# A change to a kernel

A Trainium2 kernel in Tile for eight cores. Each change is traced through the code before it is run; then its result is given, and at the end why.

## The inputs

From the reference program:

~~~python
kernel_name = 'mk_prb_d1_jaxref_r8_249ffe'
~~~

The reference program's inputs, by name, type and shape, before any split over the cores:

~~~text
L0_attn_u: bfloat16 [2, 2048, 128]
L0_attn_in_proj_w: bfloat16 [642, 128]
L0_attn_conv_w: bfloat16 [384, 1, 4]
L0_attn_conv_b: bfloat16 [384]
L0_attn_dt_bias: bfloat16 [2]
L0_attn_A_log: bfloat16 [2]
L0_attn_D_param: bfloat16 [2]
L0_attn_norm_w: bfloat16 [256]
L0_attn_out_proj_w: bfloat16 [128, 256]
L0_ffn_gate_w: bfloat16 [8, 128]
L0_ffn_w1: bfloat16 [8, 341, 128]
L0_ffn_w2: bfloat16 [8, 341, 128]
L0_ffn_w3: bfloat16 [8, 128, 341]
~~~

## The kernel

This version passes the check below.

~~~python
import contextlib
import numpy as np
import concourse.bass as bass
from concourse import mybir
BF = mybir.dt.bfloat16
F32 = mybir.dt.float32
ACT = mybir.ActivationFunctionType
ALU = mybir.AluOpType
ALL = ("core_a", "core_b", "hbm")
GROUPS = [list(range(8))]
M3 = (113, 113, 115)
CAP = 64
BUFS = {"m": 1, "h": 4, "acc0": 1, "acc1": 1, "acc2": 1}
def input_shard_spec():
    return {
        "L0_ffn_w1": (ALL, None, None),
        "L0_ffn_w2": (ALL, None, None),
        "L0_ffn_w3": (ALL, None, None),
    }
def core_table():
    t = np.zeros((8, 128, 8), np.float32)
    for r in range(8):
        j = r % 4
        t[r, :, 0] = 1.0 if j > 0 else 0.0
        t[r, :, 1] = 1.0 if j > 0 else 0.0
        t[r, :, 2] = 1.0 if j > 1 else 0.0
        t[r, :, 3] = 1.0 if j > 2 else 0.0
        t[r, :, 4] = 1.0 - t[r, :, 2]
        t[r, :, 5] = 1.0 - t[r, :, 3]
    return t
def kernel(tc, ins, outs):
    nc = tc.nc
    pe, dve, act, pool, sp = nc.tensor, nc.vector, nc.scalar, nc.gpsimd, nc.sync
    u = ins["L0_attn_u"].rearrange("b l d -> (b l) d")
    ins = {k: (v[tuple(slice(None) for _ in v.shape)]) for k, v in ins.items()}
    win = ins["L0_attn_in_proj_w"]
    pid = nc.partition_id()
    table = nc.inline_tensor(core_table(), name="core_table")
    AP = bass.AP
    with (
        tc.sbuf_pool(name="sb", bufs=1) as sb,
        tc.sbuf_pool(name="rot", bufs=3) as rot,
        tc.psum_pool(name="ps", bufs=1) as ps,
        contextlib.ExitStack() as stack,
    ):
        walls = [sb.tile([128, 8, 2 * m + 128], BF, name=f"wall{j}") for j, m in enumerate(M3)]
        sall = sb.tile([128, 8, 130], BF, name="sall")
        bigs = [sb.tile([128, 8, 256], BF, name=f"big{h}") for h in range(2)]
        cc = stack.enter_context(tc.collective(replica_groups=GROUPS, shared_outs=[t[:] for t in (*walls, sall, *bigs)], sems=6))
        ET = mybir.EngineType
        stack.enter_context(tc.manual_schedule(engines={ET.Activation, ET.Pool, ET.PE, ET.DVE, ET.SP}))
        incs = []
        def send(k, dst, src):
            incs.append(cc.remote_dma_broadcast_einops(dst[:], src, remote_sem=cc.sems[k], repeat="R p f -> S p R f"))
        def arrived(k, dst):
            cc.wait_inc(cc.sems[k], incs[k], acquire=[dst[:]])
        def bank(name, tag="m"):
            return ps.tile([128, 512], F32, name=name, tag=tag, bufs=BUFS[tag])
        def bankb(name, tag="m"):
            return ps.tile([128, 1024], BF, name=name, tag=tag, bufs=BUFS[tag])
        def bcast_row(ap1d, n):
            return ap1d.unsqueeze(0).broadcast_to([128, n])
        alog = sb.tile([128, 2], BF, name="alog")
        act.dma_start(out=alog[:], in_=bcast_row(ins["L0_attn_A_log"], 2))
        wx = sb.tile([128, 3, 128], BF, name="wx")
        act.dma_start(out=wx[:], in_=win[256:640, :].rearrange("(p j) c -> p j c", j=3))
        us = sb.tile([128, 5, 128], BF, name="us")
        pool.memset(us[:, 4, :], 0.0)
        dg = sb.tile([10, 128], BF, name="dg")
        pool.dma_start(out=dg[2:10, :], in_=ins["L0_ffn_gate_w"][:, :])
        pool.dma_start(out=dg[0:2, :], in_=win[640:642, :])
        dtb = sb.tile([128, 2], BF, name="dtb")
        act.dma_start(out=dtb[:], in_=bcast_row(ins["L0_attn_dt_bias"], 2))
        onesb = sb.tile([128, 512], BF, name="onesb")
        dve.memset(onesb[:], 1.0)
        sp.dma_start(out=us[:, 0:4, :].rearrange("p (h j) c -> p h (j c)", h=2), in_=u[bass.ds(pid * 512, 512), :].rearrange("(h p j) c -> p h (j c)", h=2, j=2))
        sp.dma_start(out=us[0:3, 4, :], in_=u[bass.ds(((pid + 7) % 8) * 512 + 509, 3), :])
        wz = sb.tile([128, 2, 128], BF, name="wz")
        w1n = sb.tile([115, 3, 128], BF, name="w1n")
        w2n = sb.tile([115, 3, 128], BF, name="w2n")
        w3n = sb.tile([128, 341], BF, name="w3n")
        for dst, src in ((w1n, ins["L0_ffn_w1"]), (w2n, ins["L0_ffn_w2"])):
            win3 = AP(tensor=src.tensor, offset=src.offset, ap=[[128, 115], [113 * 128, 3], [1, 128]])
            sp.dma_start(out=dst[:], in_=win3)
        sp.dma_start(out=w3n[:], in_=ins["L0_ffn_w3"][0, :, :])
        tab = sb.tile([128, 8], F32, name="tab")
        sp.dma_start(out=tab[:], in_=table[bass.ds(pid, 1), :, :].rearrange("o p k -> p (o k)"))
        dpar = sb.tile([128, 2], BF, name="dpar")
        sp.dma_start(out=dpar[:], in_=bcast_row(ins["L0_attn_D_param"], 2))
        nw = sb.tile([128, 2], BF, name="nw")
        sp.dma_start(out=nw[:], in_=ins["L0_attn_norm_w"].rearrange("(h p) -> p h", p=128))
        cw = sb.tile([128, 384, 4], BF, name="cw")
        sp.dma_start(out=cw[:].rearrange("p o k -> p (o k)"), in_=ins["L0_attn_conv_w"].rearrange("o a k -> (o a k)").unsqueeze(0).broadcast_to([128, 1536]))
        wo = sb.tile([128, 256], BF, name="wo")
        sp.dma_start(out=wo[:], in_=ins["L0_attn_out_proj_w"][:, :])
        cbr = sb.tile([128, 384], BF, name="cbr")
        dve.memset(cbr[:], 0.0)
        sp.dma_start(out=cbr[0:1, :], in_=ins["L0_attn_conv_b"].unsqueeze(0))
        sp.dma_start(out=wz[:], in_=win[0:256, :].rearrange("(p j) c -> p j c", j=2))
        cbc = sb.tile([128, 1], BF, name="cbc")
        for h in range(2):
            sp.dma_start(out=cbc[h * 64:(h + 1) * 64, :], in_=ins["L0_attn_conv_b"][320:384].unsqueeze(1))
        onesf = sb.tile([128, 128], F32, name="onesf")
        dve.memset(onesf[:], 1.0)
        epst = sb.tile([128, 1], F32, name="epst")
        dve.memset(epst[:], 1e-5)
        identb = sb.tile([128, 128], BF, name="identb")
        pool.affine_select(out=identb[:], in_=onesb[:, 0:128], pattern=[[1, 128]], compare_op=ALU.is_equal, fill=0.0, base=0, channel_multiplier=-1)
        identf = sb.tile([128, 128], F32, name="identf")
        pool.affine_select(out=identf[:], in_=onesf[:], pattern=[[1, 128]], compare_op=ALU.is_equal, fill=0.0, base=0, channel_multiplier=-1)
        upf = sb.tile([128, 128], F32, name="upf")
        pool.affine_select(out=upf[:], in_=onesf[:], pattern=[[1, 128]], compare_op=ALU.is_ge, fill=0.0, base=0, channel_multiplier=-1)
        wss = [sb.tile([128, 2 * m + 128], BF, name=f"ws{j}") for j, m in enumerate(M3)]
        for j, m in enumerate(M3):
            pool.memset(wss[j][96:128, 2 * m:2 * m + 128], 0.0)
        upb = sb.tile([128, 128], BF, name="upb")
        pool.affine_select(out=upb[:], in_=onesb[:, 0:128], pattern=[[1, 128]], compare_op=ALU.is_ge, fill=0.0, base=0, channel_multiplier=-1)
        iob = sb.tile([128, 128, 8], BF, name="iob")
        pool.iota(iob[:], pattern=[[1, 128], [0, 8]], base=1, channel_multiplier=0, allow_small_or_imprecise_dtypes=True)
        iota = sb.tile([128, 8], F32, name="iota")
        pool.iota(iota[:], pattern=[[1, 8]], base=0, channel_multiplier=0, allow_small_or_imprecise_dtypes=True)
        DI = sb.tile([128, 2, 128], BF, name="DI")
        for h in range(2):
            pool.tensor_tensor(out=DI[:, h, :], in0=identb[:], in1=dpar[:, h:h + 1].broadcast_to([128, 128]), op=ALU.mult)
        nw16 = sb.tile([128, 2], F32, name="nw16")
        pool.tensor_scalar(out=nw16[:], in0=nw[:], scalar1=16.0, scalar2=None, op0=ALU.mult)
        def warmup(n, tag="acc0"):
            warm = bank("warm", tag)
            for _ in range(n):
                pe.matmul(warm[:], lhsT=onesb[:, 0:128], rhs=onesb[:], start=True, stop=True)
        warmup(7)
        aneg = sb.tile([128, 2], F32, name="aneg")
        act.activation(out=aneg[:], in_=alog[:], func=ACT.Exp)
        wxT = sb.tile([128, 384], BF, name="wxT")
        wT = sb.tile([128, 4, 384], BF, name="wT")
        pwx = bankb("pwx", "h")
        for j in range(3):
            pe.transpose(pwx[:, j * 128:(j + 1) * 128], wx[:, j, :], identb[:])
        ptd = bankb("ptd", "acc1")
        dgT = sb.tile([128, 10], BF, name="dgT")
        ptu = bankb("ptu")
        for i in range(4):
            pe.transpose(ptu[:, i * 128:(i + 1) * 128], us[:, i, :], identb[:])
        uT = sb.tile([128, 512], BF, name="uT")
        unused = sb.tile([128, 1], F32, name="unused")
        act.activation(out=unused[:], in_=epst[:], func=ACT.Sqrt)
        dve.tensor_scalar(out=aneg[:], in0=aneg[:], scalar1=-1.0, scalar2=None, op0=ALU.mult)
        st6 = sb.tile([128, 5, 6], F32, name="st6")
        mv = sb.tile([128, 5, 2], F32, name="mv")
        for i in range(5):
            dve.bn_stats(st6[:, i, :], us[:, i, :])
        for i in range(5):
            dve.bn_aggr(mv[:, i, :], st6[:, i, :])
        rstd = sb.tile([128, 5], F32, name="rstd")
        pe.transpose(ptd[:, 0:10], dg[:, :], identb[0:10, 0:10])
        act.copy(wxT[:].rearrange("c (p j) -> c j p", j=3), pwx[:, 0:384].rearrange("c (j p) -> c j p", j=3))
        act.copy(uT[:], ptu[:, 0:512])
        act.copy(dgT[:], ptd[:, 0:10])
        act.activation(out=rstd[:], in_=mv[:, :, 1], func=ACT.Sqrt, bias=epst[:])
        act.activation(out=unused[:], in_=epst[:], func=ACT.Softplus)
        def expert_T(j):
            m = M3[j]
            pt = ps.tile([128, 384], BF, name=f"ptf{j}", tag=("m", "h", "acc0")[j], bufs=BUFS[("m", "h", "acc0")[j]])
            pe.transpose(pt[:, 0:m], w1n[0:m, j, :], identb[0:m, 0:m])
            pe.transpose(pt[:, 128:128 + m], w2n[0:m, j, :], identb[0:m, 0:m])
            pe.transpose(pt[0:m, 256:384], w3n[:, j * 113:j * 113 + m], identb[:])
            src = pt[:, 0:256].rearrange("p (a b) -> p a b", a=2)[:, :, 0:m]
            act.copy(wss[j][:, 0:2 * m].rearrange("p (a b) -> p a b", a=2), src)
            act.copy(wss[j][0:m, 2 * m:2 * m + 128], pt[0:m, 256:384])
        dve.reciprocal(out=rstd[:], in_=rstd[:])
        pg = bank("pg", "acc1")
        pgv = pg[:, 0:40].rearrange("p (i e) -> p i e", i=4)
        for i in range(4):
            pe.matmul(pgv[:, i, :], lhsT=uT[:, i * 128:(i + 1) * 128], rhs=dgT[:], start=True, stop=True)
        pe.matmul(pg[:, 40:50], lhsT=onesb[:, 0:128], rhs=dgT[:], start=True, stop=True)
        lg = sb.tile([128, 4, 10], F32, name="lg")
        dve.tensor_tensor(out=lg[:], in0=pg[:, 40:50].unsqueeze(1).broadcast_to([128, 4, 10]), in1=mv[:, 0:4, 0].unsqueeze(2).broadcast_to([128, 4, 10]), op=ALU.mult)
        dve.tensor_tensor(out=lg[:], in0=pgv, in1=lg[:], op=ALU.subtract)
        dve.tensor_tensor(out=lg[:], in0=lg[:], in1=rstd[:, 0:4].unsqueeze(2).broadcast_to([128, 4, 10]), op=ALU.mult)
        dtl = sb.tile([128, 2, 4], F32, name="dtl")
        dve.tensor_tensor(out=dtl[:], in0=lg[:, :, 0:2].rearrange("p i h -> p h i"), in1=dtb[:].unsqueeze(2).broadcast_to([128, 2, 4]), op=ALU.add)
        dt = sb.tile([128, 2, 4], F32, name="dt")
        act.activation(out=dt[:], in_=dtl[:], func=ACT.Softplus)
        expert_T(0)
        expert_T(1)
        expert_T(2)
        act.activation(out=unused[:], in_=epst[:], func=ACT.Exp)
        dve.tensor_tensor(out=rstd[:, 4:5], in0=rstd[:, 4:5], in1=tab[:, 0:1], op=ALU.mult)
        xn = sb.tile([128, 5, 128], BF, name="xn")
        def normed(*chunks):
            for i in chunks:
                dve.tensor_scalar(out=xn[:, i, :], in0=us[:, i, :], scalar1=mv[:, i, 0:1], scalar2=rstd[:, i:i + 1], op0=ALU.subtract, op1=ALU.mult)
        normed(4, 0, 1)
        dtA = sb.tile([128, 2, 4], F32, name="dtA")
        dve.tensor_tensor(out=dtA[:], in0=dt[:], in1=aneg[:].unsqueeze(2).broadcast_to([128, 2, 4]), op=ALU.mult)
        normed(2, 3)
        for k in range(4):
            pool.tensor_tensor(out=wT[:, k, :], in0=wxT[:], in1=cw[:, :, k], op=ALU.mult)
            if k:
                send(k - 1, walls[k - 1], wss[k - 1][:])
        DM = sb.tile([128, 2, 4, 128], BF, name="DM")
        for h in range(2):
            pool.tensor_tensor(out=DM[:, h], in0=upf[:].unsqueeze(1).broadcast_to([128, 4, 128]), in1=dt[:, h, :].unsqueeze(2).broadcast_to([128, 4, 128]), op=ALU.mult)
        cbf = sb.tile([128, 1], F32, name="cbf")
        pool.tensor_copy(cbf[:], cbc[:])
        c2w = sb.tile([128, 4, 2, 64], BF, name="c2w")
        for a in range(2):
            pool.tensor_copy(c2w[:, :, a, :], wT[:, :, 320:384])
        warmup(4, "acc2")
        pcum = bank("pcum", "acc1")
        pe.matmul(pcum[:, 0:8], lhsT=upf[:], rhs=dtA[:].rearrange("p h i -> p (h i)"), start=True, stop=True)
        cum = sb.tile([128, 2, 4], F32, name="cum")
        dve.tensor_copy(cum[:], pcum[:, 0:8].rearrange("p (h i) -> p h i", h=2))
        prs = [bank("pr"), bank("pr", "h")]
        def rows(h):
            for i in range(4):
                pe.matmul(prs[h][:, i * 128:(i + 1) * 128], lhsT=cum[:, h, i:i + 1].broadcast_to([128, 128]), rhs=identf[:], start=True, stop=True)
        rows(0)
        ptx = bankb("ptx", "acc2")
        pe.transpose(ptx[:, 512:516], xn[0:4, 4, :], identb[0:4, 0:4])
        for i in range(4):
            pe.transpose(ptx[:, i * 128:(i + 1) * 128], xn[:, i, :], identb[:])
        xT = sb.tile([128, 516], BF, name="xT")
        act.copy(xT[:, 1:4], ptx[:, 512:515])
        for h in range(2):
            act.copy(xT[:, 4 + h * 256:260 + h * 256].rearrange("c (p j) -> c j p", j=2), ptx[:, h * 256:(h + 1) * 256].rearrange("c (j p) -> c j p", j=2))
        rows(1)
        pxs = {}
        def conv_xb(i):
            px = pxs[i] = bank("px", "h" if i < 3 else "acc0")
            for k in range(4):
                pe.matmul(px[:, 0:320], lhsT=xT[:, i * 128 + k + 1:i * 128 + k + 129], rhs=wT[:, k, 0:320], start=(k == 0), stop=False)
            pe.matmul(px[:, 0:320], lhsT=onesb[:, 0:128], rhs=cbr[:, 0:320], start=False, stop=True)
        ptz = bankb("ptz", "acc0")
        for h in range(2):
            pe.transpose(ptz[:, 256 + h * 128:384 + h * 128], wo[:, h * 128:(h + 1) * 128], identb[:])
        for j in range(2):
            pe.transpose(ptz[:, j * 128:(j + 1) * 128], wz[:, j, :], identb[:])
        wzT = sb.tile([128, 256], BF, name="wzT")
        m8 = sb.tile([128, 4, 8], F32, name="m8")
        for i in range(4):
            dve.max(out=m8[:, i, :], in_=lg[:, i, 2:10])
        ed = sb.tile([128, 4], F32, name="ed")
        dve.tensor_tensor(out=ed[:], in0=m8[:, :, 1], in1=m8[:, :, 0], op=ALU.subtract)
        ix = sb.tile([128, 4, 8], mybir.dt.uint32, name="ix")
        for i in range(4):
            dve.max_index(out=ix[:, i, :], in_max=m8[:, i, :], in_values=lg[:, i, 2:10])
        ixf = sb.tile([128, 4, 2], F32, name="ixf")
        dve.tensor_copy(ixf[:], ix[:, :, 0:2])
        oh = sb.tile([128, 2, 4, 8], F32, name="oh")
        for k in range(2):
            dve.tensor_tensor(out=oh[:, k], in0=iota[:].unsqueeze(1).broadcast_to([128, 4, 8]), in1=ixf[:, :, k].unsqueeze(2).broadcast_to([128, 4, 8]), op=ALU.is_equal)
        mask = sb.tile([128, 32], BF, name="mask")
        dve.tensor_tensor(out=mask[:].rearrange("p (i e) -> p i e", i=4), in0=oh[:, 0], in1=oh[:, 1], op=ALU.add)
        pm = sb.tile([128, 4, 8], BF, name="pm")
        ovi = sb.tile([1, 1], mybir.dt.int32, name="ovi")
        def positions():
            pos = bank("pos", "acc1")
            pe.matmul(pos[:, 0:32], lhsT=upb[:], rhs=mask[:], start=True, stop=True)
            pe.matmul(pos[:, 32:64], lhsT=onesb[:, 0:128], rhs=mask[:], start=True, stop=True)
            dve.tensor_tensor(out=pm[:].rearrange("p i e -> p (i e)"), in0=pos[:, 0:32], in1=mask[:], op=ALU.mult)
            dve.tensor_reduce(out=ovi[:], in_=pos[0:1, 32:64], axis=mybir.AxisListType.X, op=ALU.max)
        P = [sb.tile([128, 2, CAP, 8], BF, name=f"P{h}") for h in range(2)]
        Pw = [sb.tile([128, 2, CAP, 8], BF, name=f"Pw{h}") for h in range(2)]
        PT = [sb.tile([128, 8, 128], BF, name=f"PT{h}") for h in range(2)]
        xg = [sb.tile([128, 2, 512], BF, name=f"xg{h}") for h in range(2)]
        def select(hf, base=0):
            for jj in range(2):
                dve.tensor_tensor(out=P[hf][:, jj], in0=iob[:, base:base + CAP, :], in1=pm[:, 2 * hf + jj, :].unsqueeze(1).broadcast_to([128, CAP, 8]), op=ALU.is_equal)
        def gather(hf, g, copy, tag="m"):
            px = bank("pgx", tag)
            pv = px[:].rearrange("c (e j s) -> c e j s", e=4, j=2)
            for jj in range(2):
                pe.matmul(pv[:, :, jj, :], lhsT=xn[:, 2 * hf + jj, :], rhs=P[hf][:, jj, :, 4 * g:4 * g + 4].rearrange("p s e -> p e s"), start=True, stop=True)
            copy(xg[hf][:, g, :], px[:])
        def weigh(hf, eng):
            for jj in range(2):
                eng.tensor_tensor(out=Pw[hf][:, jj], in0=P[hf][:, jj], in1=route[:, 2 * hf + jj, :].unsqueeze(1).broadcast_to([128, CAP, 8]), op=ALU.mult)
        def turn(hf, tag="h"):
            pt = bankb("ptp", tag)
            for e in range(8):
                pe.transpose(pt[:, e * 128:(e + 1) * 128], Pw[hf][:, :, :, e].rearrange("p j s -> p (j s)"), identb[:])
            act.copy(PT[hf][:].rearrange("p e t -> p (e t)"), pt[:])
        L = sb.tile([128, 2, 4, 128], BF, name="L")
        Ld = sb.tile([128, 2, 4, 128], BF, name="Ld")
        Ec = sb.tile([128, 4, 128], F32, name="Ec")
        for h in range(2):
            prv = prs[h][:].rearrange("p (i t) -> p i t", i=4)
            ag = rot.tile([128, 4, 128], F32, name="ag", tag="ag", bufs=2)
            dve.tensor_tensor(out=ag[:], in0=prv, in1=cum[:, h, :].unsqueeze(2).broadcast_to([128, 4, 128]), op=ALU.subtract)
            act.activation(out=Ec[h * 64:(h + 1) * 64], in_=prv[h * 64:(h + 1) * 64], func=ACT.Exp)
            act.activation(out=L[:, h], in_=ag[:], func=ACT.Exp)
        positions()
        select(0)
        act.copy(wzT[:].rearrange("c (p j) -> c j p", j=2), ptz[:, 0:256].rearrange("c (j p) -> c j p", j=2))
        woT = sb.tile([128, 2, 128], BF, name="woT")
        for h in range(2):
            act.activation(out=woT[:, h, :], in_=ptz[:, 256 + h * 128:384 + h * 128], func=ACT.Copy, scale=nw16[:, h:h + 1])
        act.activation(out=ed[:], in_=ed[:], func=ACT.Exp)
        for h in range(2):
            dve.tensor_scalar(out=L[:, h], in0=L[:, h], scalar1=1.0, scalar2=None, op0=ALU.min)
            pool.tensor_tensor(out=Ld[:, h], in0=L[:, h], in1=DM[:, h], op=ALU.mult)
        conv_xb(0)
        conv_xb(1)
        gather(0, 0, dve.tensor_copy)
        gather(0, 1, dve.tensor_copy, "h")
        tw = sb.tile([128, 2, 4], F32, name="tw")
        dve.tensor_scalar(out=tw[:, 1], in0=ed[:], scalar1=1.0, scalar2=None, op0=ALU.add)
        dve.reciprocal(out=tw[:, 0], in_=tw[:, 1])
        dve.tensor_tensor(out=tw[:, 1], in0=ed[:], in1=tw[:, 0], op=ALU.mult)
        for k in range(2):
            dve.tensor_tensor(out=oh[:, k], in0=oh[:, k], in1=tw[:, k].unsqueeze(2).broadcast_to([128, 4, 8]), op=ALU.mult)
        route = sb.tile([128, 4, 8], BF, name="route")
        dve.tensor_tensor(out=route[:], in0=oh[:, 0], in1=oh[:, 1], op=ALU.add)
        conv_xb(2)
        conv_xb(3)
        for j in range(3):
            arrived(j, walls[j])
        xB = sb.tile([128, 4, 320], BF, name="xB")
        for i in range(4):
            act.activation(out=xB[:, i, :], in_=pxs[i][:, 0:320], func=ACT.Silu)
        C2 = sb.tile([128, 512], BF, name="C2")
        def conv_c():
            pc = bank("pc", "acc2")
            for k in range(4):
                pe.matmul(pc[:], lhsT=c2w[:, k].rearrange("p a b -> p (a b)"), rhs=xT[:, k + 1:k + 513], start=(k == 0), stop=(k == 3))
            act.activation(out=C2[:], in_=pc[:], func=ACT.Silu, bias=cbf[:])
        sz = sb.tile([128, 2, 512], BF, name="sz")
        def gate_z(h, tag="m"):
            pz = bank("pz", tag)
            pe.matmul(pz[:], lhsT=wzT[:, h * 128:(h + 1) * 128], rhs=xT[:, 4:516], start=True, stop=True)
            act.activation(out=sz[:, h, :], in_=pz[:], func=ACT.Silu)
        units = [(hf, g, j) for hf in range(2) for g in range(2) for j in range(3)]
        youts = [ps.tile([128, 2, 128], F32, name=f"yout{jj}", tag=f"acc{jj + 1}", bufs=1) for jj in range(2)]
        live = {}
        ys = {}
        def first(n):
            hf, g, j = units[n]
            m, wv = M3[j], walls[j]
            p1 = bank("p1", "h")
            for e in range(4):
                pe.matmul(p1[0:m, e * 128:(e + 1) * 128], lhsT=wv[:, 4 * g + e, 0:m], rhs=xg[hf][:, g, e * 128:(e + 1) * 128], start=True, stop=True)
            s1 = rot.tile([128, 512], BF, name="s1", tag="s1", bufs=6)
            act.activation(out=s1[0:m, :], in_=p1[0:m, :], func=ACT.Silu)
            live[n] = s1
        def second(n):
            hf, g, j = units[n]
            m, wv = M3[j], walls[j]
            p2 = bank("p2", "h")
            for e in range(4):
                pe.matmul(p2[0:m, e * 128:(e + 1) * 128], lhsT=wv[:, 4 * g + e, m:2 * m], rhs=xg[hf][:, g, e * 128:(e + 1) * 128], start=True, stop=True)
            a = rot.tile([128, 512], BF, name="a", tag="a", bufs=4)
            dve.tensor_tensor(out=a[0:m, :], in0=live[n][0:m, :], in1=p2[0:m, :], op=ALU.mult)
            live[n] = a
        def third(n):
            hf, g, j = units[n]
            m, wv = M3[j], walls[j]
            if j == 0:
                ys[hf, g] = bank("y", "acc0")
            y, a = ys[hf, g], live.pop(n)
            for e in range(4):
                pe.matmul(y[:, e * 128:(e + 1) * 128], lhsT=a[0:m, e * 128:(e + 1) * 128], rhs=wv[0:m, 4 * g + e, 2 * m:2 * m + 128],
                          start=(j == 0 and e == 0), stop=(j == 2), skip_group_check=True)
        def keep(hf, g, copy):
            ysb = rot.tile([128, 512], BF, name="ysb", tag="ysb", bufs=4)
            copy(ysb[:], ys[hf, g][:])
            ys[hf, g] = ysb
        def combine(hf, g, opens=False):
            ysb = ys.pop((hf, g))
            for e in range(4):
                for jj in range(2):
                    r = slice(jj * 64, (jj + 1) * 64)
                    pe.matmul(youts[jj][:, hf, :], lhsT=PT[hf][r, 4 * g + e, :], rhs=ysb[r, e * 128:(e + 1) * 128],
                              start=(opens and e == 0), stop=True, skip_group_check=True)
        def spill(hf):
            select(hf, CAP)
            weigh(hf, pool)
            turn(hf)
            for g in range(2):
                gather(hf, g, act.copy)
                for j in range(3):
                    n = units.index((hf, g, j))
                    first(n)
                    second(n)
                    third(n)
                keep(hf, g, act.copy)
                combine(hf, g)
        o = outs[0].rearrange("b l d -> (b l) d").rearrange("(r h p j) c -> h p r (j c)", r=8, h=2, j=2)
        def finish_half(hf):
            res = sb.tile([128, 2, 128], BF, name=f"res{hf}")
            for jj in range(2):
                dve.tensor_tensor(out=res[:, jj, :], in0=t1[:, 2 * hf + jj], in1=youts[jj][:, hf, :], op=ALU.add)
            send(4 + hf, bigs[hf], res[:].rearrange("p j c -> p (j c)"))
        def store_half(hf):
            arrived(4 + hf, bigs[hf])
            for q in range(2):
                sp.dma_start(out=o[hf][:, 4 * q:4 * q + 4, :], in_=bigs[hf][:, 4 * q:4 * q + 4, :])
        BT = sb.tile([64, 512], BF, name="BT")
        Bw = sb.tile([128, 4, 2, 64], BF, name="Bw")
        Mt = sb.tile([128, 2, 4, 128], BF, name="Mt")
        R = sb.tile([128, 3, 128], F32, name="R")
        pay = sb.tile([128, 130], BF, name="pay")
        pp = sb.tile([128, 4], F32, name="pp")
        S4 = sb.tile([128, 512], F32, name="S4")
        G = sb.tile([128, 4, 128], BF, name="G")
        R16 = sb.tile([128, 3, 128], BF, name="R16")
        CP = sb.tile([128, 512], BF, name="CP")
        CE = sb.tile([128, 512], BF, name="CE")
        sel = sb.tile([128, 3, 130], BF, name="sel")
        cf = sb.tile([128, 4], F32, name="cf")
        sin = sb.tile([128, 128], F32, name="sin")
        sinb = sb.tile([128, 128], BF, name="sinb")
        yg = sb.tile([128, 2, 512], BF, name="yg")
        sq = sb.tile([128, 2, 512], BF, name="sq")
        rr = sb.tile([128, 4], F32, name="rr")
        rsx = sb.tile([128, 4], F32, name="rsx")
        rsg = sb.tile([128, 4], mybir.dt.int32, name="rsg")
        rst = sb.tile([128, 4], F32, name="rst")
        t1 = sb.tile([128, 4, 128], F32, name="t1")
        held = {}
        def bt():
            ptb = bankb("ptb", "h")
            for i in range(4):
                pe.transpose(ptb[0:64, i * 128:(i + 1) * 128], xB[:, i, 256:320], identb[:])
            act.copy(BT[:], ptb[0:64, 0:512])
        def weighted_b():
            for h in range(2):
                dve.tensor_tensor(out=Bw[:, :, h, :], in0=xB[:, :, 256:320], in1=Ld[:, h, :, 127].unsqueeze(2).broadcast_to([128, 4, 64]), op=ALU.mult)
        def decays():
            dve.memset(pp[:, 0:1], 1.0)
            dve.tensor_copy(pp[:, 1:2], Ec[:, 0, 127:128])
            for i in range(1, 3):
                dve.tensor_tensor(out=pp[:, i + 1:i + 2], in0=pp[:, i:i + 1], in1=Ec[:, i, 127:128], op=ALU.mult)
            dve.tensor_tensor(out=pay[:, 128:130].bitcast(F32), in0=pp[:, 3:4], in1=Ec[:, 3, 127:128], op=ALU.mult)
        def state_products():
            psS = bank("psS")
            for i in range(4):
                for h in range(2):
                    pe.matmul(psS[h * 64:(h + 1) * 64, i * 128:(i + 1) * 128], lhsT=Bw[:, i, h, :], rhs=xB[:, i, h * 128:(h + 1) * 128], start=True, stop=True)
            act.copy(S4[:], psS[:])
        def states():
            dve.tensor_copy(R[:, 0, :], S4[:, 0:128])
            for i in range(1, 4):
                dst = R[:, i, :] if i < 3 else pay[:, 0:128]
                dve.scalar_tensor_tensor(out=dst, in0=R[:, i - 1, :], scalar=Ec[:, i, 127:128], in1=S4[:, i * 128:(i + 1) * 128], op0=ALU.mult, op1=ALU.add)
            send(3, sall, pay[:])
        def scaled_c():
            pool.tensor_tensor(out=CE[:], in0=C2[:], in1=Ec[:].rearrange("p i t -> p (i t)"), op=ALU.mult)
        def carried_c():
            pool.tensor_copy(R16[:], R[:])
            pool.tensor_tensor(out=CP[:].rearrange("p (i t) -> p i t", i=4), in0=CE[:].rearrange("p (i t) -> p i t", i=4), in1=pp[:].unsqueeze(2).broadcast_to([128, 4, 128]), op=ALU.mult)
        def gram():
            pgm = bank("pgm", "h")
            for i in range(4):
                pe.matmul(pgm[:, i * 128:(i + 1) * 128], lhsT=BT[:, i * 128:(i + 1) * 128], rhs=C2[0:64, i * 128:(i + 1) * 128], start=True, stop=True)
            act.copy(G[:].rearrange("p i t -> p (i t)"), pgm[:])
        def mix(h):
            dve.tensor_tensor(out=Mt[:, h], in0=Ld[:, h], in1=G[:], op=ALU.mult)
            pool.tensor_tensor(out=Mt[:, h], in0=Mt[:, h], in1=DI[:, h, :].unsqueeze(1).broadcast_to([128, 4, 128]), op=ALU.add)
        def carry_in():
            dve.tensor_copy(sel[:], sall[:, bass.ds((pid // 4) * 4, 3), :])
            selD = sel[:, :, 128:130].bitcast(F32)
            pool.tensor_scalar(out=cf[:, 3:4], in0=selD[:, 1, :], scalar1=tab[:, 2:3], scalar2=tab[:, 4:5], op0=ALU.mult, op1=ALU.add)
            pool.tensor_scalar(out=cf[:, 2:3], in0=selD[:, 2, :], scalar1=tab[:, 3:4], scalar2=tab[:, 5:6], op0=ALU.mult, op1=ALU.add)
            pool.tensor_scalar(out=cf[:, 1:2], in0=cf[:, 2:3], scalar1=tab[:, 2:3], scalar2=None, op0=ALU.mult)
            pool.tensor_scalar(out=cf[:, 0:1], in0=cf[:, 2:3], scalar1=cf[:, 3:4], scalar2=tab[:, 1:2], op0=ALU.mult, op1=ALU.mult)
        def carry_mix():
            dve.tensor_scalar(out=sin[:], in0=sel[:, 0, 0:128], scalar1=cf[:, 0:1], scalar2=None, op0=ALU.mult)
            dve.scalar_tensor_tensor(out=sin[:], in0=sel[:, 1, 0:128], scalar=cf[:, 1:2], in1=sin[:], op0=ALU.mult, op1=ALU.add)
            dve.scalar_tensor_tensor(out=sinb[:], in0=sel[:, 2, 0:128], scalar=tab[:, 3:4], in1=sin[:], op0=ALU.mult, op1=ALU.add)
        def local_outputs(h):
            py = held[h] = bank("py", ("m", "h")[h])
            hs = slice(h * 64, (h + 1) * 64)
            for i in range(4):
                pe.matmul(py[:, i * 128:(i + 1) * 128], lhsT=xB[:, i, h * 128:(h + 1) * 128], rhs=Mt[:, h, i, :], start=(i == 0), stop=False, skip_group_check=True)
            for i in range(1, 4):
                pe.matmul(py[:, i * 128:(i + 1) * 128], lhsT=R16[hs, i - 1, :], rhs=CE[hs, i * 128:(i + 1) * 128], start=False, stop=False, skip_group_check=True)
        def carried_outputs(h):
            hs = slice(h * 64, (h + 1) * 64)
            pe.matmul(held[h][:], lhsT=sinb[hs, :], rhs=CP[hs, :], start=False, stop=True, skip_group_check=True)
            dve.tensor_tensor(out=yg[:, h, :], in0=held[h][:], in1=sz[:, h, :], op=ALU.mult)
            if h:
                act.activation(out=sq[:, h, :], in_=yg[:, h, :], func=ACT.Square)
            else:
                pool.tensor_tensor(out=sq[:, h, :], in0=yg[:, h, :], in1=yg[:, h, :], op=ALU.mult)
        def square_sums():
            pss = held["pss"] = bank("pss", "h")
            sqv = sq[:].rearrange("p h (q t j) -> p h q j t", q=2, j=2)
            for i in range(4):
                for h in range(2):
                    pe.matmul(pss[:, i:i + 1], lhsT=sqv[:, h, i // 2, i % 2, :], rhs=onesb[:, 0:1], start=(h == 0), stop=(h == 1))
            dve.tensor_scalar(out=rsx[:], in0=pss[:, 0:4], scalar1=256e-5, scalar2=None, op0=ALU.add)
            dve.tensor_scalar(out=rsg[:], in0=rsx[:].bitcast(mybir.dt.int32), scalar1=1, scalar2=None, op0=ALU.logical_shift_right)
            dve.tensor_scalar(out=rr[:].bitcast(mybir.dt.int32), in0=rsg[:], scalar1=-1.0, scalar2=float(0x5F3759DF), op0=ALU.mult, op1=ALU.add)
        def newton():
            for _ in range(2):
                pool.tensor_tensor(out=rst[:], in0=rr[:], in1=rr[:], op=ALU.mult)
                pool.tensor_tensor(out=rst[:], in0=rst[:], in1=rsx[:], op=ALU.mult)
                pool.tensor_scalar(out=rst[:], in0=rst[:], scalar1=-0.5, scalar2=1.5, op0=ALU.mult, op1=ALU.add)
                pool.tensor_tensor(out=rr[:], in0=rr[:], in1=rst[:], op=ALU.mult)
        def project():
            pm = held["pm"] = bank("pm")
            ygv = yg[:].rearrange("p h (q t j) -> p h q j t", q=2, j=2)
            for i in range(4):
                for h in range(2):
                    pe.matmul(pm[:, i * 128:(i + 1) * 128], lhsT=ygv[:, h, i // 2, i % 2, :], rhs=woT[:, h, :], start=(h == 0), stop=(h == 1))
        def residual():
            for i in range(4):
                dve.scalar_tensor_tensor(out=t1[:, i, :], in0=held["pm"][:, i * 128:(i + 1) * 128], scalar=rr[:, i:i + 1], in1=us[:, i, :], op0=ALU.mult, op1=ALU.add)
        weigh(0, pool)
        select(1)
        first(0)
        conv_c()
        bt()
        first(1)
        weighted_b()
        state_products()
        decays()
        scaled_c()
        second(0)
        first(2)
        gram()
        states()
        second(1)
        first(3)
        mix(0)
        carried_c()
        arrived(3, sall)
        plan = {
            0: [lambda: gather(1, 0, dve.tensor_copy, "h"), lambda: gate_z(0)],
            1: [carry_in, lambda: mix(1), lambda: gate_z(1, "h"), lambda: weigh(1, pool)],
            2: [lambda: gather(1, 1, dve.tensor_copy), lambda: keep(0, 0, act.copy)],
            3: [carry_mix, lambda: turn(0, "m")],
            4: [lambda: local_outputs(0), lambda: carried_outputs(0)],
            5: [lambda: combine(0, 0, True), lambda: keep(0, 1, act.copy), lambda: local_outputs(1), lambda: carried_outputs(1)],
            6: [lambda: turn(1)],
            7: [lambda: combine(0, 1), square_sums, project],
            8: [newton, lambda: keep(1, 0, act.copy)],
            10: [residual, lambda: combine(1, 0)],
            11: [lambda: keep(1, 1, act.copy), lambda: combine(1, 1)],
        }
        for n in range(12):
            if n + 4 < 12:
                first(n + 4)
            if n + 2 < 12:
                second(n + 2)
            third(n)
            for f in plan.get(n, ()):
                f()
            if n == 7:
                over = nc.values_load(ovi[0:1, 0:1], engines=(ET.Activation, ET.Pool, ET.PE, ET.DVE), min_val=0, max_val=128)
        with tc.If(over > CAP, preferred_fallthrough_block=False):
            spill(0)
            spill(1)
        for hf in range(2):
            finish_half(hf)
        for hf in range(2):
            store_half(hf)
~~~

## The check

Each version is built for the chip and then run in the instruction-level simulator with its race detector on. The run must end, and the outputs must be finite and agree with the reference within bounds. A version can fail by a data race, a semaphore race, a deadlock, NaN or inf, wrong values, a read of memory that it has not written, or a refusal by the build. The simulator fills memory that was never written with NaN and refuses most reads of bytes that still belong to an earlier tile. Tile gives a tile its slot at its first write; tiles of one tag take their slots in the order in which the code first writes them, while other ready work may be reordered; a deadlock over slots is found when the kernel is built.

## Change 1, to the kernel above

~~~diff
--- before.py
+++ after.py
@@ -85,12 +85,12 @@
         sp.dma_start(out=w3n[:], in_=ins["L0_ffn_w3"][0, :, :])
         tab = sb.tile([128, 8], F32, name="tab")
         sp.dma_start(out=tab[:], in_=table[bass.ds(pid, 1), :, :].rearrange("o p k -> p (o k)"))
+        cw = sb.tile([128, 384, 4], BF, name="cw")
+        sp.dma_start(out=cw[:].rearrange("p o k -> p (o k)"), in_=ins["L0_attn_conv_w"].rearrange("o a k -> (o a k)").unsqueeze(0).broadcast_to([128, 1536]))
+        nw = sb.tile([128, 2], BF, name="nw")
+        sp.dma_start(out=nw[:], in_=ins["L0_attn_norm_w"].rearrange("(h p) -> p h", p=128))
         dpar = sb.tile([128, 2], BF, name="dpar")
         sp.dma_start(out=dpar[:], in_=bcast_row(ins["L0_attn_D_param"], 2))
-        nw = sb.tile([128, 2], BF, name="nw")
-        sp.dma_start(out=nw[:], in_=ins["L0_attn_norm_w"].rearrange("(h p) -> p h", p=128))
-        cw = sb.tile([128, 384, 4], BF, name="cw")
-        sp.dma_start(out=cw[:].rearrange("p o k -> p (o k)"), in_=ins["L0_attn_conv_w"].rearrange("o a k -> (o a k)").unsqueeze(0).broadcast_to([128, 1536]))
         wo = sb.tile([128, 256], BF, name="wo")
         sp.dma_start(out=wo[:], in_=ins["L0_attn_out_proj_w"][:, :])
         cbr = sb.tile([128, 384], BF, name="cbr")
@@ -119,11 +119,6 @@
         pool.iota(iob[:], pattern=[[1, 128], [0, 8]], base=1, channel_multiplier=0, allow_small_or_imprecise_dtypes=True)
         iota = sb.tile([128, 8], F32, name="iota")
         pool.iota(iota[:], pattern=[[1, 8]], base=0, channel_multiplier=0, allow_small_or_imprecise_dtypes=True)
-        DI = sb.tile([128, 2, 128], BF, name="DI")
-        for h in range(2):
-            pool.tensor_tensor(out=DI[:, h, :], in0=identb[:], in1=dpar[:, h:h + 1].broadcast_to([128, 128]), op=ALU.mult)
-        nw16 = sb.tile([128, 2], F32, name="nw16")
-        pool.tensor_scalar(out=nw16[:], in0=nw[:], scalar1=16.0, scalar2=None, op0=ALU.mult)
         def warmup(n, tag="acc0"):
             warm = bank("warm", tag)
             for _ in range(n):
@@ -198,6 +193,8 @@
             pool.tensor_tensor(out=wT[:, k, :], in0=wxT[:], in1=cw[:, :, k], op=ALU.mult)
             if k:
                 send(k - 1, walls[k - 1], wss[k - 1][:])
+        nw16 = sb.tile([128, 2], F32, name="nw16")
+        pool.tensor_scalar(out=nw16[:], in0=nw[:], scalar1=16.0, scalar2=None, op0=ALU.mult)
         DM = sb.tile([128, 2, 4, 128], BF, name="DM")
         for h in range(2):
             pool.tensor_tensor(out=DM[:, h], in0=upf[:].unsqueeze(1).broadcast_to([128, 4, 128]), in1=dt[:, h, :].unsqueeze(2).broadcast_to([128, 4, 128]), op=ALU.mult)
@@ -211,6 +208,16 @@
         pe.matmul(pcum[:, 0:8], lhsT=upf[:], rhs=dtA[:].rearrange("p h i -> p (h i)"), start=True, stop=True)
         cum = sb.tile([128, 2, 4], F32, name="cum")
         dve.tensor_copy(cum[:], pcum[:, 0:8].rearrange("p (h i) -> p h i", h=2))
+        ptz = bankb("ptz", "acc0")
+        for h in range(2):
+            pe.transpose(ptz[:, 256 + h * 128:384 + h * 128], wo[:, h * 128:(h + 1) * 128], identb[:])
+        for j in range(2):
+            pe.transpose(ptz[:, j * 128:(j + 1) * 128], wz[:, j, :], identb[:])
+        wzT = sb.tile([128, 256], BF, name="wzT")
+        act.copy(wzT[:].rearrange("c (p j) -> c j p", j=2), ptz[:, 0:256].rearrange("c (j p) -> c j p", j=2))
+        woT = sb.tile([128, 2, 128], BF, name="woT")
+        for h in range(2):
+            act.activation(out=woT[:, h, :], in_=ptz[:, 256 + h * 128:384 + h * 128], func=ACT.Copy, scale=nw16[:, h:h + 1])
         prs = [bank("pr"), bank("pr", "h")]
         def rows(h):
             for i in range(4):
@@ -231,12 +238,6 @@
             for k in range(4):
                 pe.matmul(px[:, 0:320], lhsT=xT[:, i * 128 + k + 1:i * 128 + k + 129], rhs=wT[:, k, 0:320], start=(k == 0), stop=False)
             pe.matmul(px[:, 0:320], lhsT=onesb[:, 0:128], rhs=cbr[:, 0:320], start=False, stop=True)
-        ptz = bankb("ptz", "acc0")
-        for h in range(2):
-            pe.transpose(ptz[:, 256 + h * 128:384 + h * 128], wo[:, h * 128:(h + 1) * 128], identb[:])
-        for j in range(2):
-            pe.transpose(ptz[:, j * 128:(j + 1) * 128], wz[:, j, :], identb[:])
-        wzT = sb.tile([128, 256], BF, name="wzT")
         m8 = sb.tile([128, 4, 8], F32, name="m8")
         for i in range(4):
             dve.max(out=m8[:, i, :], in_=lg[:, i, 2:10])
@@ -292,10 +293,6 @@
             act.activation(out=L[:, h], in_=ag[:], func=ACT.Exp)
         positions()
         select(0)
-        act.copy(wzT[:].rearrange("c (p j) -> c j p", j=2), ptz[:, 0:256].rearrange("c (j p) -> c j p", j=2))
-        woT = sb.tile([128, 2, 128], BF, name="woT")
-        for h in range(2):
-            act.activation(out=woT[:, h, :], in_=ptz[:, 256 + h * 128:384 + h * 128], func=ACT.Copy, scale=nw16[:, h:h + 1])
         act.activation(out=ed[:], in_=ed[:], func=ACT.Exp)
         for h in range(2):
             dve.tensor_scalar(out=L[:, h], in0=L[:, h], scalar1=1.0, scalar2=None, op0=ALU.min)
@@ -447,7 +444,6 @@
         def scaled_c():
             pool.tensor_tensor(out=CE[:], in0=C2[:], in1=Ec[:].rearrange("p i t -> p (i t)"), op=ALU.mult)
         def carried_c():
-            pool.tensor_copy(R16[:], R[:])
             pool.tensor_tensor(out=CP[:].rearrange("p (i t) -> p i t", i=4), in0=CE[:].rearrange("p (i t) -> p i t", i=4), in1=pp[:].unsqueeze(2).broadcast_to([128, 4, 128]), op=ALU.mult)
         def gram():
             pgm = bank("pgm", "h")
@@ -494,10 +490,9 @@
             dve.tensor_scalar(out=rr[:].bitcast(mybir.dt.int32), in0=rsg[:], scalar1=-1.0, scalar2=float(0x5F3759DF), op0=ALU.mult, op1=ALU.add)
         def newton():
             for _ in range(2):
-                pool.tensor_tensor(out=rst[:], in0=rr[:], in1=rr[:], op=ALU.mult)
-                pool.tensor_tensor(out=rst[:], in0=rst[:], in1=rsx[:], op=ALU.mult)
-                pool.tensor_scalar(out=rst[:], in0=rst[:], scalar1=-0.5, scalar2=1.5, op0=ALU.mult, op1=ALU.add)
-                pool.tensor_tensor(out=rr[:], in0=rr[:], in1=rst[:], op=ALU.mult)
+                dve.tensor_tensor(out=rst[:], in0=rr[:], in1=rr[:], op=ALU.mult)
+                dve.scalar_tensor_tensor(out=rst[:], in0=rst[:], scalar=-0.5, in1=rsx[:], op0=ALU.mult, op1=ALU.mult)
+                dve.scalar_tensor_tensor(out=rr[:], in0=rst[:], scalar=1.5, in1=rr[:], op0=ALU.add, op1=ALU.mult)
         def project():
             pm = held["pm"] = bank("pm")
             ygv = yg[:].rearrange("p h (q t j) -> p h q j t", q=2, j=2)
@@ -507,6 +502,9 @@
         def residual():
             for i in range(4):
                 dve.scalar_tensor_tensor(out=t1[:, i, :], in0=held["pm"][:, i * 128:(i + 1) * 128], scalar=rr[:, i:i + 1], in1=us[:, i, :], op0=ALU.mult, op1=ALU.add)
+        DI = sb.tile([128, 2, 128], BF, name="DI")
+        for h in range(2):
+            pool.tensor_tensor(out=DI[:, h, :], in0=identb[:], in1=dpar[:, h:h + 1].broadcast_to([128, 128]), op=ALU.mult)
         weigh(0, pool)
         select(1)
         first(0)
@@ -524,19 +522,19 @@
         second(1)
         first(3)
         mix(0)
-        carried_c()
+        pool.tensor_copy(R16[:], R[:])
         arrived(3, sall)
         plan = {
             0: [lambda: gather(1, 0, dve.tensor_copy, "h"), lambda: gate_z(0)],
-            1: [carry_in, lambda: mix(1), lambda: gate_z(1, "h"), lambda: weigh(1, pool)],
-            2: [lambda: gather(1, 1, dve.tensor_copy), lambda: keep(0, 0, act.copy)],
-            3: [carry_mix, lambda: turn(0, "m")],
-            4: [lambda: local_outputs(0), lambda: carried_outputs(0)],
-            5: [lambda: combine(0, 0, True), lambda: keep(0, 1, act.copy), lambda: local_outputs(1), lambda: carried_outputs(1)],
-            6: [lambda: turn(1)],
-            7: [lambda: combine(0, 1), square_sums, project],
-            8: [newton, lambda: keep(1, 0, act.copy)],
-            10: [residual, lambda: combine(1, 0)],
+            1: [carry_in, carried_c, lambda: mix(1), lambda: gate_z(1, "h"), lambda: weigh(1, pool)],
+            2: [lambda: gather(1, 1, dve.tensor_copy), lambda: keep(0, 0, act.copy), carry_mix],
+            3: [lambda: turn(0, "m")],
+            4: [lambda: local_outputs(0), lambda: carried_outputs(0), lambda: local_outputs(1), lambda: carried_outputs(1)],
+            5: [lambda: combine(0, 0, True), lambda: keep(0, 1, act.copy)],
+            6: [square_sums, project, newton],
+            7: [lambda: turn(1), lambda: combine(0, 1)],
+            8: [residual, lambda: keep(1, 0, act.copy)],
+            10: [lambda: combine(1, 0)],
             11: [lambda: keep(1, 1, act.copy), lambda: combine(1, 1)],
         }
         for n in range(12):
@@ -547,12 +545,14 @@
             third(n)
             for f in plan.get(n, ()):
                 f()
-            if n == 7:
+            if n == 5:
                 over = nc.values_load(ovi[0:1, 0:1], engines=(ET.Activation, ET.Pool, ET.PE, ET.DVE), min_val=0, max_val=128)
+            if n == 8:
+                with tc.If(over > CAP, preferred_fallthrough_block=False):
+                    spill(0)
+                finish_half(0)
         with tc.If(over > CAP, preferred_fallthrough_block=False):
-            spill(0)
             spill(1)
-        for hf in range(2):
-            finish_half(hf)
+        finish_half(1)
         for hf in range(2):
             store_half(hf)
~~~

### Trace

1. The hunks in order.
 - Hunk 1: the SP loads of `cw`, `nw` and `dpar` change order. Tiles and shapes are unchanged.
 - Hunk 2: `DI` and `nw16` leave the early Pool stream.
 - Hunk 3: `nw16` is made on Pool after the `wT` loop.
 - Hunks 4 to 6: `ptz` (tag "acc0", 1 buffer), its transposes, `wzT` and `woT` move up to just after `cum`. The old places are emptied.
 - Hunk 7: `carried_c` loses the `R16` copy.
 - Hunk 8: `newton` moves to DVE, three instructions per round.
 - Hunk 9: `DI` is made on Pool before `weigh(0, pool)`.
 - Hunk 10: the `R16` copy follows `mix(0)`. The plan shifts `carried_c`, `carry_mix`, `local_outputs(1)`, `carried_outputs(1)`, `square_sums`, `project`, `newton`, `turn(1)` and `residual`.
 - Hunk 11: `over` is loaded at n=5. `spill(0)` goes into an `If` at n=8, followed by `finish_half(0)`. The later `If` holds only `spill(1)`.

2. Moved inputs. `nw16` reads `nw`, `DI` reads `dpar` and `identb`, and the `wT` loop reads `cw`; each has its DMA or `affine_select` earlier in the code. `DI` is first read in `mix(0)`, called after `for h in range(2): pool.tensor_tensor(out=DI[:, h, :]...`. The functions `mix`, `project` and `gate_z` find `DI`, `woT` and `wzT` bound before any call. This closes.

3. Does the early `ptz` break "acc0"? First writes with that tag run `warm`, `ptf2`, `ptz`, `px` (i=3), then the `y` tiles. `ptf2` is freed by the two `act.copy` calls in `expert_T(2)`, which stand earlier on ACT. `ptz` is freed by the two `woT` activations, now earlier than `conv_xb(3)`. The order within the tag is unchanged.

4. Can ACT and Pool wait on each other around `woT`? ACT waits at `scale=nw16[:, h:h + 1]` for Pool. Before `nw16`, Pool runs four `wT` products, which need `wxT` (an early ACT copy) and `cw`, and sends 0 to 2, which need `wss`, filled by `expert_T` before that point on ACT. Nothing in Pool's prefix needs ACT work after `woT`. PE, having issued the four transposes, goes on to `rows(0)`; its "m" slot comes from `ptf0`, already evacuated. No cycle arises.

5. The chain `R16`, `CP`, `sinb`. `states()` writes `R[:, 0:3]` on DVE before `pool.tensor_copy(R16[:], R[:])`. The first read of `R16` is in `local_outputs(0)` at n=4. `CP` is made at n=1 from `CE` and `pp`, both written before the loop, and read at n=4. `carry_mix` at n=2 needs `sel` (DVE, n=1) and `cf` (Pool, n=1); `carried_outputs(0)` reads `sinb` at n=4. All writers precede readers.

6. The "m" tag, one buffer, by trip:
 - n=0: `pz`, freed by the ACT Silu.
 - n=2: `pgx`, freed by the DVE copy.
 - n=3: `ptp`, freed by the ACT copy.
 - n=4: `py` for h=0, freed by the `yg` product.
 - n=6: `pm`, freed by `residual` at n=8.

 Between n=6 and n=8 no other "m" tile is asked for, since `turn(1)` uses its default "h". In `spill(0)`, `gather` wants "m", and `residual` stands before the `If` in the plan of n=8. This closes.

7. The "h" tag, four buffers. At n=4 PE needs `p1` (unit 8), `p2` (unit 6) and `py` for h=1. `p1` is freed by ACT and `p2` by DVE, whose earlier instructions depend on no later PE work. `py` is freed by the second `yg`. At n=6 `pss` is freed by the `rsx` instruction, and at n=7 `ptp` by an ACT copy. `square_sums` reads `sq[:, 0]` from Pool and `sq[:, 1]` from ACT, both issued at n=4. There is no back dependence.

8. `newton` arithmetic: `rst = rr*rr`, then `rst = (rst * -0.5) * rsx`, then `rr = (rst + 1.5) * rr`. This equals the removed four instructions up to rounding. All operands are SBUF F32 [128, 4] tiles starting at partition 0, so the Trainium skill's VectorE quadrant hazard does not arise. That skill also says back-to-back dependent VectorE work needs a wait; Tile's tracking emits it, and the manual schedule printed here fixes order, with no manual semaphore.

9. What is live when `spill(0)` begins after n=8? `first` has run through unit 11 (at n=7), `second` through unit 10, `third` through unit 8. So `live` holds `a` tiles 9 and 10 and `s1` tile 11. `spill(0)` uses keys 0 to 5, all popped earlier, so the dictionary does not collide. The `y` of (1,0) has been copied by `keep(1, 0, ...)` in the same trip, so "acc0" is free for the spill's `y`. In "ysb" only the tile of (1,0) is live, of four.

10. Could rotating slots deadlock? The spill takes six `s1` and six `a` tiles while one `s1` (of 6) and two `a` (of 4) stay live past the `If`. Under strict rotation the third new `a` would land on tile 9's slot (allocation 13, 13 mod 4 = 1 = 9 mod 4), whose reader `third(9)` comes after the `If`. Tile, however, allocates from a free pool at first write. Two `a` slots remain free, and each spill tile is consumed by its own `third`, so the spill can proceed. This holds as far as that allocation rule reaches.

11. Does `spill(0)` overwrite anything still needed? It rewrites `P[0]`, `Pw[0]`, `PT[0]` and `xg[0]`. Their last ordinary readers are `weigh(0, pool)` before the loop, `turn(0)` at n=3, `combine(0, 1)` at n=7 and `second(5)` at n=3; `third` does not read `xg`. `pm` and `route` are read only. Nothing of half 0 is used later.

12. The accumulators. `combine(0, 0, True)` at n=5 sets start on e=0 for each `youts[jj]`, clearing that whole bank's bits. `combine(0, 1)` and the spill add to columns `[:, 0, :]`. `finish_half(0)` then reads those columns on DVE, with half 0 complete. `combine(1, 0)` at n=10 writes `[:, 1, :]` without start: the bits of those columns are clear, so e=0 of g=0 overwrites and later ones add, as the Trainium skill's PSUM page describes for groups in disjoint columns.

13. The DVE read of `youts[jj][:, 0, :]` and the later PE write share a bank. The Trainium skill calls a same-bank access by two engines a collision whatever the address. Both touch one tile, and Tile serializes same-bank pairs within a tensor, so PE at n=10 waits for the two `res` additions. DVE needs nothing from PE after n=8 for them. No race and no cycle.

14. Sends and arrivals. `incs` is indexed by append order: 0, 1, 2 in the `wT` loop, 3 in `states`, 4 after the first `If`, 5 after the second. `finish_half(0)` stands outside the `with`, so send 4 is unconditional on all eight cores. Each uses its own `cc.sems[k]`. `bigs[0]` has no reader before `arrived(4)`. `res0` and `res1` are separate tiles. A core that spills only delays its peers.

15. `over` is loaded at n=5, long after `ovi` is written in `positions()`, on the four engines whose instructions the spill uses. It feeds both `If`s. `t1` for half 0 is written by `residual` at n=8 before `finish_half(0)`, and `rr` is final at n=6.

16. Weighing. Every moved producer still precedes its reader and no slot order turns into a cycle. The riskiest new access is the mid-loop `spill(0)`, with tiles live across it; it is closed by `live.pop(n)` for units 0 to 5, by `keep(1, 0, act.copy)` standing before it, and by free-pool allocation. The early `youts` read is closed by bank tracking. The remaining doubt is slot handling across the `If`. A pass is forecast.

Verdict before the run: it passes the check (chance of passing: 80 in 100).

### Result

The version deadlocked.

~~~text
concourse.bass_interp.DeadlockException: Deadlock detected!
Tile s1_864 (needed by I-840, BassTileConditionalBlock from kernel.py::551) is waiting for a slot of tag 's1' (without tag= or offset=, a tile's tag is its name) of pool 'rot' (bufs=6); only 1 of that tag's slots is held (by s1_792), but this control-flow block can't start until as many are free as its body uses.
If the tiles on a line above must be live at the same time, raise bufs= for their tag or give some of them another tag.
Core 0, ins I-994, InstTensorTensor from kernel.py::389 deadlocked waiting for instruction I-991, InstMatmult from kernel.py::370 to complete in instruction I-994
Core 0, ins I-994, InstTensorTensor from kernel.py::389 deadlocked waiting for instruction I-840, BassTileConditionalBlock from kernel.py::551 to start in instruction I-994
Core 0, ins I-995, InstTensorTensor from kernel.py::389 deadlocked waiting for instruction I-992, InstMatmult from kernel.py::370 to complete in instruction I-995
Core 0, ins I-995, InstTensorTensor from kernel.py::389 deadlocked waiting for instruction I-994, InstTensorTensor from kernel.py::389 to start in instruction I-995
Core 0, ins I-996, InstRemoteDMABroadcastHostgenTriggerAnt from kernel.py::54 deadlocked waiting for instruction I-995, InstTensorTensor from kernel.py::389 to complete in instruction I-996
Core 0, ins I-996, InstRemoteDMABroadcastHostgenTriggerAnt from kernel.py::54 deadlocked waiting for instruction I-994, InstTensorTensor from kernel.py::389 to complete in instruction I-996
Core 0, ins I-996, InstRemoteDMABroadcastHostgenTriggerAnt from kernel.py::54 deadlocked waiting for instruction I-840, BassTileConditionalBlock from kernel.py::551 to start in instruction I-996
Core 0, ins I-998, InstMatmult from kernel.py::348 deadlocked waiting for instruction I-840, BassTileConditionalBlock from kernel.py::551 to start in instruction I-998
[cut]
~~~

## Trying a fix

The message says that the conditional block at line 551, needing tile s1_864, cannot start: tag 's1' has bufs=6, s1_792 holds one slot, and as many must be free as the body uses. `spill(0)` calls `first` for six units, so six `s1` tiles, while five slots are free. The holder is likely unit 11: `first(11)` ran at n=7 and `second(11)` comes at n=9, behind the block. The placement of `spill(0)` at n=8 sets this off. Tag "a" has the same slip: units 9 and 10 are held out of four, and the body makes six tiles. A repair must supply 6+1 `s1` and 6+2 `a` slots; raising `bufs` keeps the early half. "ysb" needs 2+1 of four. The message is cut after I-998.

~~~diff
--- before.py
+++ after.py
@@ -338,5 +338,5 @@
             for e in range(4):
                 pe.matmul(p1[0:m, e * 128:(e + 1) * 128], lhsT=wv[:, 4 * g + e, 0:m], rhs=xg[hf][:, g, e * 128:(e + 1) * 128], start=True, stop=True)
-            s1 = rot.tile([128, 512], BF, name="s1", tag="s1", bufs=6)
+            s1 = rot.tile([128, 512], BF, name="s1", tag="s1", bufs=7)
             act.activation(out=s1[0:m, :], in_=p1[0:m, :], func=ACT.Silu)
             live[n] = s1
@@ -347,5 +347,5 @@
             for e in range(4):
                 pe.matmul(p2[0:m, e * 128:(e + 1) * 128], lhsT=wv[:, 4 * g + e, m:2 * m], rhs=xg[hf][:, g, e * 128:(e + 1) * 128], start=True, stop=True)
-            a = rot.tile([128, 512], BF, name="a", tag="a", bufs=4)
+            a = rot.tile([128, 512], BF, name="a", tag="a", bufs=8)
             dve.tensor_tensor(out=a[0:m, :], in0=live[n][0:m, :], in1=p2[0:m, :], op=ALU.mult)
             live[n] = a
~~~

With seven `s1` and eight `a` slots, the body's six tiles of each fit beside the one and two held. Five more slots of 1 KiB per partition are small against the SBUF space. The PSUM tags that the body takes, "m", "h" and "acc0", have no tile live across the block. The remaining risk is that the deadlock hid a second fault in the early `spill(0)` or in the reordered plan; a pass is more likely. Chance of passing: 84 in 100.

The patched version passed the check.

The run confirms that seven `s1` and eight `a` slots let the block start and that the version ends with correct values; the patched version was not run on a chip. It cures the fault for the check and gives up only five slots of SBUF, with the early `spill(0)` kept. No run tested the `a` hunk alone. That a repair must supply 6+2 `a` slots is not shown. The first kernel's one block wrote twelve `s1` and twelve `a` tiles with six and four slots, with no unit live across it, and passed. Separate tags for the spill's `s1` and `a` tiles would be another place to mend.

## Why change 1 failed

The deciding rule comes from the message: a control-flow block needs as many slots of a tag free as its body uses for the tiles it allocates before it starts. A tile whose reader stands behind the block, where the manual schedule keeps it, keeps its slot until the block has run, so each waits for the other. Before the change both spills stood after the loop, when no unit was live.

On a chip. The build stops while the instructions are being ordered, so no program exists and nothing reaches a chip.

The trace in hindsight. Step 10 went wrong. Step 9 had already counted the live tiles correctly. Step 10 then argued: "Two `a` slots remain free, and each spill tile is consumed by its own `third`, so the spill can proceed."

That assumes the body claims slots one tile at a time, as straight-line code does. By the message, the block must find its slots free before it starts. Step 10 also gave the counts for `s1` but tested only `a`. The loop's `if n + 4 < 12: first(n + 4)`, which runs ahead of `second(n + 2)`, shows the live `s1` tile before any run.

Whether `a` would have blocked too is likely but unproven, since the patched version raised both counts together. Step 16 rested on step 10, so its forecast fell with it; its "remaining doubt" named the right place.

To carry over. When an `If` whose body allocates rotating tiles is moved into a software-pipelined loop, count for each tag the tiles live across it and the slots its body uses. For a tag of which no tile is live across it, these can be fewer than the tiles it writes, since a body can use a slot again. The block needs the slots for the tiles its body allocates free before it starts, so there must be enough slots for these and for the tiles live across it, or the body must allocate them in tags that no tile live across it holds. Slots for every tile the body writes, beside those held, are a safe count.
